# A change to a kernel

A Trainium2 kernel in raw Bass for eight cores. Each change is traced through the code before it is run; then its result is given, and at the end why.

## The inputs

From the reference program:

~~~python
kernel_name = 'mk_seq_postln_d1_jaxref_1024_2b0b7f'
~~~

The reference program's inputs, by name, type and shape, before any split over the cores:

~~~text
L0_attn_x: float32 [4, 4096, 1024]
L0_attn_W_in: float32 [1024, 3072]
L0_attn_b_in: float32 [3072]
L0_attn_k0: float32 [1, 1024, 128]
L0_attn_k1: float32 [1, 1024, 128]
L0_attn_gamma: float32 [1024]
L0_attn_beta: float32 [1024]
L0_attn_W_out: float32 [1024, 1024]
L0_attn_b_out: float32 [1024]
L0_ffn_norm1_w: float32 [1024]
L0_ffn_w1: float32 [4096, 1024]
L0_ffn_act_scale: float32 [1]
L0_ffn_act_bias: float32 [1]
L0_ffn_norm2_w: float32 [4096]
L0_ffn_w2: float32 [1024, 4096]
~~~

## The kernel

This version passes the check below.

~~~python
import numpy as np
import ml_dtypes
import concourse.bass as bass
import concourse.mybir as mybir
from concourse.bass_utils import run_bass_kernel_spmd
F32 = mybir.dt.float32
BF16 = mybir.dt.bfloat16
F16 = mybir.dt.float16
F8 = mybir.dt.float8e4
OP = mybir.AluOpType
ACT = mybir.ActivationFunctionType
AX = mybir.AxisListType.X
BFnp = ml_dtypes.bfloat16
D = 1024
OPROJ = 3072
HID = 4096
KS = 128
TILE = 128
NHALO = 2
NT = 16
NALL = NHALO + NT
NWELEM = float(HID * D)
_TRIG_NAMES = ("wf1a", "wf1b", "wf2a", "wf2b", "winv1", "nwinv1", "winv2",
               "mc", "mi", "mb")
def _phase_pair(phase_int, sgn):
    P = np.mod(phase_int, 256).astype(np.int64)
    S = np.asarray(sgn, np.float64).copy()
    quarter = (P % 64 == 0)
    v0 = np.select([P == 0, P == 64, P == 128, P == 192], [0.0, 1.0, 0.0, -1.0])
    S = np.where(quarter, S * v0, S)
    P = np.where(quarter, 64, P)
    return P.astype(np.float32), S.astype(np.float32)
def _host_consts():
    N = 256
    t = np.arange(N)[:, None]
    f = np.arange(128)[None, :]
    c = {}
    def put(name, phase, sgn):
        P, S = _phase_pair(phase, np.broadcast_to(np.asarray(sgn, np.float64),
                                                  P0.shape))
        c["P_" + name] = P
        c["SGN_" + name] = S
    P0 = np.zeros((128, 128))
    put("wf1a", t[:128] * f + 64, 1.0)
    put("wf1b", t[128:] * f + 64, 1.0)
    ph = t * f
    ph[:, 0:1] = 128 * t + 64
    sg = np.full((N, 128), -1.0)
    sg[:, 0] = 1.0
    put("wf2a", ph[:128], sg[:128])
    put("wf2b", ph[128:], sg[128:])
    fr = np.arange(128)[:, None]
    j = np.arange(128, 256)[None, :]
    ph1 = fr * j + 64
    sg1 = np.where(fr == 0, 1.0 / N, 2.0 / N) * np.ones_like(j, dtype=np.float64)
    put("winv1", ph1, sg1)
    put("nwinv1", ph1, -sg1)
    ph2 = fr * j
    ph2[0:1, :] = 128 * j + 64
    sg2 = np.full((128, 128), -2.0 / N)
    sg2[0, :] = 1.0 / N
    put("winv2", ph2, sg2)
    kk = np.arange(KS)[:, None]
    put("mc", kk * f + 64, 1.0)
    phi = kk * f
    sgi = np.full((KS, 128), -1.0)
    sgi[:, 0] = 0.0
    put("mi", phi, sgi)
    phb = kk * f + 64
    phb[:, 0:1] = 128 * kk + 64
    put("mb", phb, 1.0)
    c["trig_p"] = np.concatenate([c.pop("P_" + n) for n in _TRIG_NAMES], axis=1)
    c["trig_s"] = np.concatenate([c.pop("SGN_" + n) for n in _TRIG_NAMES], axis=1)
    c["ones_sq"] = np.ones((128, 128), np.float32)
    return c
_CONST_SPECS = (("trig_p", [128, 1280], F32), ("trig_s", [128, 1280], F32),
                ("ones_sq", [128, 128], F32))
_ENGS = ("tensor", "vector", "scalar", "gpsimd", "sync")
_DMA_LANES = {"DS": 12, "DQ": 12}
_SEMS = (("T", "V", "S", "Q")
         + tuple(f"DS{i}" for i in range(_DMA_LANES["DS"]))
         + tuple(f"DQ{i}" for i in range(_DMA_LANES["DQ"])))
_INC = {"tensor": "T", "vector": "V", "scalar": "S", "gpsimd": "Q"}
class Sch:
    def __init__(self):
        self.ops = {e: [] for e in _ENGS}
        self.cnt = {s: 0 for s in _SEMS}
        self.lane = {"DS": 0, "DQ": 0}
    @staticmethod
    def _flat(toks):
        out = []
        def rec(d):
            if not d:
                return
            if isinstance(d, tuple) and len(d) == 2 and isinstance(d[0], str):
                out.append(d)
                return
            for x in d:
                rec(x)
        rec(tuple(toks))
        return tuple(out)
    def op(self, eng, fn, after=(), inc=True):
        sem = _INC[eng] if inc else None
        if sem:
            self.cnt[sem] += 1
        self.ops[eng].append((fn, self._flat(after), sem, 1))
        return (sem, self.cnt[sem]) if sem else None
    def dma(self, eng, out, in_, after=(), **kw):
        q = "DQ" if eng == "gpsimd" else "DS"
        sem = f"{q}{self.lane[q]}"
        self.lane[q] = (self.lane[q] + 1) % _DMA_LANES[q]
        after = self._flat(after)
        if self.cnt[sem] > 0:
            after = after + ((sem, self.cnt[sem]),)
        self.cnt[sem] += 16
        self.ops[eng].append((lambda e: e.dma_start(out=out, in_=in_, **kw), after, sem, 16))
        return (sem, self.cnt[sem])
    def everything(self):
        return tuple((s, v) for s, v in self.cnt.items() if v > 0)
    def replay(self, eng_name, e, sems):
        waited = {}
        for fn, after, sem, by in self.ops[eng_name]:
            need = {}
            for s, v in after:
                if waited.get(s, 0) < v:
                    waited[s] = v
                    need[s] = v
            need = list(need.items())
            for s, v in need[:-1]:
                e.wait_ge(sems[s], v)
            inst = fn(e)
            if need:
                inst.wait_op(sems[need[-1][0]], need[-1][1], "sem-ge")
            if sem:
                inst.then_inc(sems[sem], by)
class Arena:
    def __init__(self, nc):
        self.nc = nc
        self.base = (nc.sbuf_base + 31) // 32 * 32
        self.total = nc.sbuf_top - self.base
        self.cur = 0
    def alloc(self, name, shape, dtype):
        per_part = int(np.prod(shape[1:])) * mybir.dt.size(dtype)
        off = (self.cur + 31) // 32 * 32
        self.cur = off + per_part
        assert self.cur <= self.total, \
            f"SBUF arena overflow at {name}: {self.cur} > {self.total}"
        return self.nc.alloc_sbuf_tensor_at(name, shape, dtype,
                                            offset=self.base + off)
def build_nc():
    nc = bass.Bass("TRN2", target_bir_lowering=False)
    dram = {}
    def din(name, shape, dtype=F32):
        dram[name] = nc.dram_tensor(name, shape, dtype, kind="ExternalInput").ap()
        return dram[name]
    x_own = din("x_own", [NT * TILE, D])
    x_halo = din("x_halo", [NHALO * TILE, D])
    hm = din("hm", [128, NHALO])
    W_in = din("W_in", [D, OPROJ])
    b_in = din("b_in", [1, OPROJ])
    kT_d = [din("k0_t", [KS, D]), din("k1_t", [KS, D])]
    gamma_t = din("gamma_t", [128, 8])
    beta_t = din("beta_t", [128, 8])
    W_out = din("W_out", [D, D])
    b_out = din("b_out", [1, D])
    nw1_r = din("nw1_r", [1, D])
    w1_t = din("w1_t", [D, HID])
    as_i = din("as_i", [1, 1])
    ab_i = din("ab_i", [1, 1])
    nw2_r = din("nw2_r", [1, HID])
    w2_t = din("w2_t", [HID, D])
    for cn, cs, cdt in _CONST_SPECS:
        din("c_" + cn, cs, cdt)
    out_d = nc.dram_tensor("out", [NT * TILE, D], F32, kind="ExternalOutput").ap()
    sc_xp = nc.dram_tensor("sc_xp", [NT * TILE, D], BF16, kind="Internal").ap()
    ar = Arena(nc)
    A = ar.alloc
    ones_sq = A("ones_sq", [128, 128], F32)
    trig = A("trig", [128, 7 * 128], BF16)
    trigk = A("trigk", [128, 3 * 128], F32)
    hm_s = A("hm_s", [128, NHALO], F32)
    gamma_s = A("gamma_s", [128, 8], F32)
    beta_s = A("beta_s", [128, 8], F32)
    cc = A("cc", [128, 4], F32)
    asab = A("asab", [128, 2], F32)
    wsum = [A(f"wsum{i}", [128, 32], F32) for i in range(2)]
    wq = [A(f"wq{i}", [128, 4], F32) for i in range(2)]
    ln = {p: A("ln" + p, [128, 5 * NALL], F32) for p in "12"}
    nw1r = A("nw1r", [128, D], BF16)
    stat = A("stat", [128, 8 * NT], F32)
    ch = A("ch", [128, 8 * 2 * NT], F32)
    mv3 = A("mv3", [128, 5 * NT], F32)
    bnst = A("bnst", [128, 24], F32)
    ss2 = A("ss2", [128, 4 * NT], F32)
    am2 = A("am2", [128, 4 * NT], F32)
    stg = [A(f"stg{i}", [128, 1024], F32) for i in range(3)]
    o_wq1 = ar.cur
    wq1 = A("wq1", [128, 8 * HID], F8)
    o_wq2 = ar.cur
    wq2a = A("wq2a", [128, 16 * D], F8)
    o_free = ar.cur
    Wg = [A(f"Wg{g}", [128, 8 * D], BF16) for g in range(3)]
    Wo = A("Wo", [128, 8 * D], BF16)
    Ktab = [[A(f"K{k}{n}", [128, D], BF16) for n in "CIB"] for k in range(2)]
    beff = [A(f"beff{g}", [128, D], BF16) for g in range(3)]
    bo = A("bo", [128, D], BF16)
    xr = [A(f"xr{i}", [128, D], F32) for i in range(4)]
    xn = [A(f"xn{i}", [128, D], BF16) for i in range(2)]
    xnT = [A(f"xnT{i}", [128, D], BF16) for i in range(3)]
    v_b = [A(f"v{i}", [128, D], BF16) for i in range(2)]
    x1_b = A("x1b", [128, D], BF16)
    x2_b = A("x2b", [128, D], BF16)
    y1 = [A(f"y1_{i}", [128, D], BF16) for i in range(2)]
    y2 = A("y2", [128, D], BF16)
    y2T = A("y2T", [128, D], BF16)
    Pb = [A(f"Pb{i}", [128, D], BF16) for i in range(4)]
    xpo = A("xpo", [128, D], BF16)
    ar.cur = o_wq1
    wst = [A(f"wst{i}", [128, D], F32) for i in range(8)]
    ar.cur = o_wq2
    stg += [A(f"stg{i}", [128, 1024], F32) for i in range(3, 7)]
    ar.cur = o_free + 8 * D * 2
    tg = [A(f"tg{i}", [128, 1280], F32) for i in range(5)]
    ar.cur = o_free
    wq2b = A("wq2b", [128, 16 * D], F8)
    nw2r = A("nw2r", [128, HID], BF16)
    t1 = A("t1", [128, D], F32)
    sqj = A("sqj", [128, D], BF16)
    xq1 = A("xq1", [128, D], BF16)
    xq1T = [A(f"xq1T{i}", [128, D], BF16) for i in range(2)]
    r1s = [A(f"r1s{i}", [128, D], F32) for i in range(2)]
    t2f = [A(f"t2f{i}", [128, D], F32) for i in range(4)]
    q16 = [A(f"q16{i}", [128, D], F16) for i in range(2)]
    xq2o = [A(f"xq2o{i}", [128, D], BF16) for i in range(2)]
    xq2T = [A(f"xq2T{i}", [128, D], BF16) for i in range(4)]
    xp_t = [A(f"xp{i}", [128, D], BF16) for i in range(3)]
    out_t = A("outb", [128, D], F32)
    sch = Sch()
    op, dma = sch.op, sch.dma
    from contextlib import ExitStack
    ctx = ExitStack()
    ps = [ctx.enter_context(nc.psum_tensor(f"ps{i}", [128, 1024], F32)) for i in range(4)]
    sems = {s: ctx.enter_context(nc.semaphore("sem_" + s)) for s in _SEMS}
    free = {}
    F = free.get
    nrot = [0]
    def rot():
        i = nrot[0] % 4
        nrot[0] += 1
        return i, F(f"ps{i}")
    def half(i, h):
        return ps[i][:, h * 512:(h + 1) * 512]
    def act(out, in_, func, after=(), **kw):
        return op("scalar", lambda e: e.activation(out, in_, func, **kw), after)
    def tt(out, a, b, o, after=()):
        return op("vector", lambda e: e.tensor_tensor(out, a, b, o), after)
    def ts(out, a, s1, s2, o0, o1=None, after=()):
        if o1 is None:
            return op("vector", lambda e: e.tensor_scalar(out, a, s1, None, o0), after)
        return op("vector", lambda e: e.tensor_scalar(out, a, s1, s2, o0, o1), after)
    def stt(out, a, s, b, o0, o1, after=()):
        return op("vector", lambda e: e.scalar_tensor_tensor(out, a, s, b, o0, o1), after)
    def table(sid, after=()):
        op("scalar", lambda e: e.add_instruction(mybir.InstLoadActFuncSet(
            name=nc.get_next_instruction_name(), act_func_set_id=sid, ins=[], outs=[])),
           after, inc=False)
    from concourse.hw_specs import get_activation_tables
    sin_set = sqrt_set = None
    for _i, _funcs in enumerate(get_activation_tables(nc.m.arch).values()):
        fs = set(_funcs)
        if sin_set is None and ACT.Sin in fs:
            sin_set = _i
        if sqrt_set is None and {ACT.Identity, ACT.Square, ACT.Relu, ACT.Abs, ACT.Sign,
                                 ACT.Sqrt}.issubset(fs):
            sqrt_set = _i
    MAGIC = 12582912.0
    tok_c = None
    for i, val in enumerate((1e-5, 1e-8, -MAGIC)):
        tok_c = op("vector", (lambda i, val: lambda e: e.memset(cc[:, i:i + 1], val))(i, val))
    eps5, eps8, nmagic = (cc[:, i:i + 1] for i in range(3))
    def xsrc(j):
        return x_halo[j * TILE:(j + 1) * TILE, :] if j < NHALO else \
            x_own[(j - NHALO) * TILE:(j - NHALO + 1) * TILE, :]
    tok_x, tok_ln1, tok_xn, tok_xnT, tok_xadd = {}, {}, {}, {}, {}
    tok_v, tok_x1, tok_x2, tok_y1, tok_y2, tok_y2T = {}, {}, {}, {}, {}, {}
    tok_r, tok_ln2, tok_st, out_ps = {}, {}, {}, {}
    def xload(j):
        tok_x[j] = dma("sync", xr[j % 4][:], xsrc(j), (F(f"xr{j % 4}"),))
    xload(0)
    tok_tp = dma("sync", tg[0][:], dram["c_trig_p"])
    tok_ts = dma("sync", tg[1][:], dram["c_trig_s"])
    tok_ones = dma("sync", ones_sq[:], dram["c_ones_sq"])
    tok_gm = dma("sync", gamma_s[:], gamma_t)
    tok_bt = dma("sync", beta_s[:], beta_t)
    tok_kT = [dma("sync", stg[3][:], kT_d[0])]
    tok_bin = [dma("sync", stg[0][:], b_in[0, 0:D].partition_broadcast(128))]
    xload(1)
    tok_hm = dma("sync", hm_s[:], hm)
    tok_kT.append(dma("sync", stg[4][:], kT_d[1]))
    for g in (1, 2):
        tok_bin.append(dma("sync", stg[g][:],
                           b_in[0, g * D:(g + 1) * D].partition_broadcast(128)))
    tok_as = dma("sync", asab[:, 0:1], as_i[0, :].partition_broadcast(128))
    tok_ab = dma("sync", asab[:, 1:2], ab_i[0, :].partition_broadcast(128))
    xload(2)
    xload(3)
    tok_wst = [None] * 24
    def wst_load(p, after=()):
        g, c = divmod(p, 8)
        tok_wst[p] = dma("gpsimd", wst[p % 8][:],
                         W_in[c * 128:(c + 1) * 128, g * D:(g + 1) * D], after)
    for p in range(8):
        wst_load(p)
    tok_bo = dma("gpsimd", bo[:], b_out[0, :].partition_broadcast(128))
    tok_nw1 = dma("gpsimd", nw1r[:], nw1_r[0, :].partition_broadcast(128))
    _tp = 2.0 * np.pi
    _chi = float(np.float32(_tp / 256.0))
    _clo = float(np.float32(_tp / 256.0 - np.float64(_chi)))
    _thi = float(np.float32(_tp))
    _tlo = float(np.float32(_tp - np.float64(_thi)))
    table(sin_set)
    tP, tS, tA, tB, tC = (t[:] for t in tg)
    k = ts(tA, tP, _chi, None, OP.mult, after=(tok_tp,))
    k = stt(tB, tP, _clo, tA, OP.mult, OP.add, (k,))
    k = ts(tA, tP, 128.5, None, OP.is_gt, after=(k,))
    k = stt(tC, tA, -_thi, tB, OP.mult, OP.add, (k,))
    k = stt(tB, tA, -_tlo, tC, OP.mult, OP.add, (k,))
    k = act(tC, tB, ACT.Sin, (k,))
    table(sqrt_set)
    tok_trig = tt(trig[:], tg[4][:, 0:896], tg[1][:, 0:896], OP.mult, (k, tok_ts))
    tok_trigk = tt(trigk[:], tg[4][:, 896:1280], tg[1][:, 896:1280], OP.mult)
    wf = {n: trig[:, i * 128:(i + 1) * 128] for i, n in enumerate(_TRIG_NAMES[:7])}
    km = [trigk[:, i * 128:(i + 1) * 128] for i in range(3)]
    betab = stg[5]
    tok_bb = None
    for c in range(8):
        tok_bb = ts(betab[:, c * 128:(c + 1) * 128], ones_sq[:], beta_s[:, c:c + 1], None,
                    OP.mult, after=(tok_ones, tok_bt))
    tok_boh = ts(bo[:], bo[:], 0.5, None, OP.mult, after=(tok_bo,))
    def ln_stats(pre, j, buf, sink, after):
        o = 5 * j
        nmu, var, std, rs, nmr = (ln[pre][:, o + i:o + i + 1] for i in range(5))
        a = act(sink[:], buf[:], ACT.Identity, after, scale=-1.0 / (32.0 * D), accum_out=nmu)
        b = act(sink[:], buf[:], ACT.Square, (a,), scale=1.0 / 32.0, bias=nmu, accum_out=var)
        return act(std, var, ACT.Sqrt, (b, tok_c), bias=eps5)
    def ln_tiny(pre, j, tok):
        o = 5 * j
        nmu, var, std, rs, nmr = (ln[pre][:, o + i:o + i + 1] for i in range(5))
        a = op("vector", lambda e: e.reciprocal(rs, std), (tok,))
        return ts(nmr, nmu, rs, 32.0, OP.mult, OP.mult, (a,))
    def ln_norm(pre, j, buf, dst, tok):
        o = 5 * j
        rs, nmr = ln[pre][:, o + 3:o + 4], ln[pre][:, o + 4:o + 5]
        return act(dst[:], buf[:], ACT.Identity, (tok,), scale=rs, bias=nmr)
    def ln1_stats(j):
        t = ln_stats("1", j, xr[j % 4], xn[j % 2], (tok_x[j], F(f"xn{j % 2}")))
        tok_ln1[j] = ln_tiny("1", j, t)
    def ln1_norm(j):
        tok_xn[j] = ln_norm("1", j, xr[j % 4], xn[j % 2], tok_ln1[j])
        if j < NHALO:
            free[f"xr{j % 4}"] = tok_xn[j]
        tok_xnT[j] = dma("sync", xnT[j % 3][:].rearrange("p (j r) -> p j r", j=8), xn[j % 2][:],
                         (tok_xn[j], F(f"xnT{j % 3}")), transpose=True)
        free[f"xn{j % 2}"] = tok_xnT[j]
    ln1_stats(0)
    tok_wg = [None] * 3
    tok_beff = [None] * 3
    def third(g):
        i, fr = rot()
        mm = ev = None
        for c in range(8):
            p = g * 8 + c
            for h in range(2):
                mm = op("tensor", (lambda c, p, h: lambda e: e.matmul(
                    half(i, h), betab[:, c * 128:(c + 1) * 128],
                    wst[p % 8][:, h * 512:(h + 1) * 512], start=(c == 0), stop=(c == 7),
                    skip_group_check=True))(c, p, h),
                    (tok_wst[p], tok_bb, fr if c == 0 else None), inc=(h == 1))
            ev = ts(Wg[g][:, c * D:(c + 1) * D], wst[p % 8][:], gamma_s[:, c:c + 1], None,
                    OP.mult, after=(tok_wst[p], tok_gm))
            if p + 8 < 24:
                wst_load(p + 8, (mm, ev))
        tok_wg[g] = ev
        tok_beff[g] = tt(beff[g][:], ps[i][:], stg[g][:], OP.add, (mm, tok_bin[g]))
        free[f"ps{i}"] = tok_beff[g]
        if g == 2:
            free["wst"] = (mm, ev)
            free["stg5"] = mm
    tok_K = [None, None]
    def filters(k_):
        ev = None
        for n in range(3):
            i, fr = rot()
            mm = None
            for h in range(2):
                mm = op("tensor", (lambda n, h, i: lambda e: e.matmul(
                    half(i, h), km[n], stg[3 + k_][:, h * 512:(h + 1) * 512],
                    start=True, stop=True))(n, h, i), (fr, tok_trigk, tok_kT[k_]), inc=(h == 1))
            ev = act(Ktab[k_][n][:], ps[i][:], ACT.Identity, (mm,))
            free[f"ps{i}"] = ev
        free[f"stg{3 + k_}"] = mm
        tok_K[k_] = ev
    def project(j, g):
        i, fr = rot()
        mm = None
        for h in range(2):
            for c in range(8):
                mm = op("tensor", (lambda h, c: lambda e: e.matmul(
                    half(i, h), xnT[j % 3][:, c * 128:(c + 1) * 128],
                    Wg[g][:, c * D + h * 512:c * D + (h + 1) * 512],
                    start=(c == 0), stop=(c == 7)))(h, c),
                    (tok_xnT[j], tok_wg[g], fr) if h == 0 and c == 0 else (),
                    inc=(h == 1 and c == 7))
        if g == (2 if j >= 2 else j):
            free[f"xnT{j % 3}"] = mm
        return i, mm
    def proj_v(j):
        i, mm = project(j, 0)
        if j == NALL - 1:
            free["Wg0"] = mm
        dst = v_b[j % 2]
        t = tt(dst[:], ps[i][:], beff[0][:], OP.add, (mm, tok_beff[0], F(f"v{j % 2}")))
        free[f"ps{i}"] = t
        if j < NHALO:
            t = ts(dst[:], dst[:], hm_s[:, j:j + 1], None, OP.mult, after=(t, tok_hm))
        tok_v[j] = t
    def proj_gate(j, g):
        i, mm = project(j, g)
        dst = (x1_b, x2_b)[g - 1]
        t = tt(dst[:], ps[i][:], beff[g][:], OP.add, (mm, tok_beff[g], F(f"x{g}")))
        free[f"ps{i}"] = t
        (tok_x1, tok_x2)[g - 1][j] = t
    def conv_fwd(k_, prev, cur, tp, tc):
        banks = []
        for a, b in (("wf1a", "wf1b"), ("wf2a", "wf2b")):
            i, fr = rot()
            mm = None
            for h in range(2):
                s = slice(h * 512, (h + 1) * 512)
                op("tensor", (lambda a, i, h, s: lambda e: e.matmul(
                    half(i, h), wf[a], prev[:, s], start=True, stop=False))(a, i, h, s),
                    (fr, tp, tok_trig), inc=False)
                mm = op("tensor", (lambda b, i, h, s: lambda e: e.matmul(
                    half(i, h), wf[b], cur[:, s], start=False, stop=True))(b, i, h, s),
                    (tc,), inc=(h == 1))
            banks.append((i, mm))
        return banks
    def conv_prod(k_, banks):
        toks = []
        for n, (re, tab) in enumerate(((0, 0), (0, 1), (1, 1), (1, 2))):
            i, mm = banks[re]
            toks.append(tt(Pb[n][:], ps[i][:], Ktab[k_][tab][:], OP.mult,
                           (mm, tok_K[k_], F(f"Pb{n}"))))
            free[f"ps{i}"] = toks[-1]
        return toks
    def conv_inv(toks):
        i, fr = rot()
        mm = None
        for n, w in enumerate(("winv1", "winv2", "nwinv1", "winv2")):
            for h in range(2):
                s = slice(h * 512, (h + 1) * 512)
                mm = op("tensor", (lambda n, w, h, s: lambda e: e.matmul(
                    half(i, h), wf[w], Pb[n][:, s], start=(n == 0), stop=(n == 3),
                    skip_group_check=True))(n, w, h, s),
                    (fr, toks[n]), inc=(n == 3 and h == 1))
        for n in range(4):
            free[f"Pb{n}"] = mm
        return i, mm
    def gate1(j, i, mm):
        tok_y1[j] = tt(y1[j % 2][:], ps[i][:], x1_b[:], OP.mult,
                       (mm, tok_x1[j], F(f"y1_{j % 2}")))
        free[f"ps{i}"] = tok_y1[j]
        free["x1"] = tok_y1[j]
    def gate2(j, i, mm):
        tok_y2[j] = tt(y2[:], ps[i][:], x2_b[:], OP.mult, (mm, tok_x2[j], F("y2")))
        free[f"ps{i}"] = tok_y2[j]
        free["x2"] = tok_y2[j]
        tok_y2T[j] = dma("sync", y2T[:].rearrange("p (j r) -> p j r", j=8), y2[:],
                         (tok_y2[j], F("y2T")), transpose=True)
        free["y2"] = tok_y2T[j]
    def project_out(j):
        i, fr = rot()
        mm = None
        for h in range(2):
            for c in range(8):
                mm = op("tensor", (lambda h, c: lambda e: e.matmul(
                    half(i, h), y2T[:, c * 128:(c + 1) * 128],
                    Wo[:, c * D + h * 512:c * D + (h + 1) * 512],
                    start=(c == 0), stop=(c == 7)))(h, c),
                    (tok_y2T[j], tok_wo, fr) if h == 0 and c == 0 else (),
                    inc=(h == 1 and c == 7))
        free["y2T"] = mm
        out_ps[j] = (i, mm)
    def residual(j):
        i, mm = out_ps[j]
        b = xr[j % 4]
        tok_r[j] = stt(b[:], b[:], 2.0, ps[i][:], OP.mult, OP.add, (mm, tok_xadd[j]))
        free[f"ps{i}"] = tok_r[j]
    def w_piece(w, n):
        if w == 0:
            c, dc = divmod(n, 8)
            return (w1_t[dc * 128:(dc + 1) * 128, c * 1024:(c + 1) * 1024],
                    wq1[:, dc * HID + c * 1024:dc * HID + (c + 1) * 1024])
        return (w2_t[n * 128:(n + 1) * 128, :],
                (wq2a, wq2b)[n // 16][:, (n % 16) * D:(n % 16 + 1) * D])
    jobs = [("sum", 0, n) for n in range(32)] + [("sum", 1, n) for n in range(8)]
    for n in range(24):
        jobs += [("round", 0, n), ("sum", 1, 8 + n)]
    jobs += [("round", 0, n) for n in range(24, 32)]
    jobs += [("round", 1, n) for n in range(32)]
    order7 = (6, 3, 4, 0, 1, 2, 5)
    jbuf = [order7[k % 7] if k < 96 else k % 3 for k in range(128)]
    jnext = [None] * 128
    first = []
    seen = {}
    for k_, b_ in enumerate(jbuf):
        if b_ in seen:
            jnext[seen[b_]] = k_
        else:
            first.append(k_)
        seen[b_] = k_
    jload = [None] * 128
    tok_wsum = [[None] * 32, [None] * 32]
    tok_wqd = {}
    tok_scale = [None, None]
    njob = [0]
    def job_load(k_):
        kind, w, n = jobs[k_]
        b = jbuf[k_]
        jload[k_] = dma("gpsimd", stg[b][:], w_piece(w, n)[0], (F(f"stg{b}"),))
    def work(count):
        for k_ in range(njob[0], min(128, njob[0] + count)):
            kind, w, n = jobs[k_]
            b = stg[jbuf[k_]]
            if kind == "sum":
                t = act(b[:], b[:], ACT.Abs, (jload[k_],), accum_out=wsum[w][:, n:n + 1])
                tok_wsum[w][n] = t
            else:
                dst = w_piece(w, n)[1]
                over = free["wst"] if w == 0 else free["Wg0"] if n >= 16 else None
                u = op("gpsimd", (lambda b, w: lambda e: e.tensor_scalar(
                    b[:], b[:], wq[w][:, 1:2], MAGIC, OP.mult, OP.add))(b, w),
                    (jload[k_], tok_scale[w]))
                t = act(dst, b[:], ACT.Sign, (u, tok_c, over), bias=nmagic, saturate=False)
                tok_wqd[w, n] = t
            free[f"stg{jbuf[k_]}"] = t
            if jnext[k_] is not None:
                job_load(jnext[k_])
        njob[0] = min(128, njob[0] + count)
    def mean_a(w):
        free[f"tot{w}"] = op("vector", lambda e: e.reduce_sum(
            wq[w][:, 0:1], wsum[w][:], axis=AX), tuple(tok_wsum[w]))
    def mean_b(w):
        i, fr = rot()
        mm = op("tensor", lambda e: e.matmul(ps[i][:, 0:1], ones_sq[:], wq[w][:, 0:1],
                                             start=True, stop=True), (fr, free[f"tot{w}"]))
        t = ts(wq[w][:, 2:3], ps[i][:, 0:1], 1.0 / NWELEM, 1e-5, OP.mult, OP.max, (mm,))
        free[f"ps{i}"] = t
        tok_scale[w] = op("vector", lambda e: e.reciprocal(wq[w][:, 1:2], wq[w][:, 2:3]), (t,))
    def step(i, w_a=0, w_b=0, mean=None):
        c2 = NHALO <= i - 1 < NALL
        c1 = 1 <= i < NALL
        if c2:
            f2 = conv_fwd(1, y1[(i - 2) % 2], y1[(i - 1) % 2], tok_y1[i - 2], tok_y1[i - 1])
            free[f"y1_{i % 2}"] = f2[1][1]
        if NHALO <= i - 2 < NALL:
            residual(i - 2)
        if i + 1 < NALL:
            ln1_norm(i + 1)
        if NHALO <= i - 2 < NALL:
            s2 = ln_stats("2", i - 2, xr[(i - 2) % 4], xpo, (tok_r[i - 2], F("xpo")))
        if c2:
            p2 = conv_prod(1, f2)
        if c1:
            proj_gate(i, 1)
        if mean is not None:
            mean_a(mean)
        if c2:
            g2 = conv_inv(p2)
            gate2(i - 1, *g2)
        if NHALO <= i - 2 < NALL:
            tok_ln2[i - 2] = ln_tiny("2", i - 2, s2)
        work(w_a)
        if NHALO <= i - 2 < NALL:
            j = i - 2
            t = ln_norm("2", j, xr[j % 4], xpo, tok_ln2[j])
            free[f"xr{j % 4}"] = t
            if 4 <= i + 2 < NALL:
                xload(i + 2)
            tok_st[j] = dma("sync", sc_xp[(j - NHALO) * TILE:(j - NHALO + 1) * TILE, :], xpo[:],
                            (t,))
            free["xpo"] = tok_st[j]
        elif 4 <= i + 2 < NALL:
            xload(i + 2)
        if c1 and i >= NHALO:
            proj_gate(i, 2)
        if c1:
            f1 = conv_fwd(0, v_b[(i - 1) % 2], v_b[i % 2], tok_v[i - 1], tok_v[i])
            free[f"v{(i + 1) % 2}"] = f1[1][1]
            p1 = conv_prod(0, f1)
        if i + 1 < NALL:
            proj_v(i + 1)
        if mean is not None:
            mean_b(mean)
        work(w_b)
        if c1:
            g1 = conv_inv(p1)
            gate1(i, *g1)
        if 0 <= i + 2 < NALL:
            ln1_stats(i + 2)
        if NHALO <= i + 1 < NALL:
            j = i + 1
            tok_xadd[j] = op("gpsimd", (lambda j: lambda e: e.tensor_tensor(
                xr[j % 4][:], xr[j % 4][:], bo[:], OP.add))(j), (tok_xn[j], tok_boh))
        if c2:
            project_out(i - 1)
    third(0)
    step(-1)
    filters(0)
    step(0)
    filters(1)
    third(1)
    tok_wo = tuple(dma("gpsimd", Wo[:, c * D:(c + 1) * D], W_out[c * 128:(c + 1) * 128, :])
                   for c in range(8))
    step(1)
    third(2)
    free["stg0"], free["stg1"], free["stg2"] = tok_beff
    for k_ in first:
        job_load(k_)
    done_sum = [False, False]
    for i in range(2, NALL + 2):
        mean = None
        for w, last in ((0, 31), (1, 87)):
            if njob[0] > last and not done_sum[w]:
                mean, done_sum[w] = w, True
        if i <= 15:
            step(i, 3, 5, mean)
        elif i == 16:
            step(i, 0, 5, mean)
        elif i == 17:
            step(i, 3, 4, mean)
        else:
            step(i, 2, 2, mean)
    assert njob[0] == 128 and all(done_sum)
    over = sch.everything()
    tok_nw2 = dma("gpsimd", nw2r[:], nw2_r[0, :].partition_broadcast(128), over)
    wdone = [tuple(tok_wqd[w, n] for n in range(32)) for w in range(2)]
    def col(buf, n, t, i):
        return buf[:, n * t + i:n * t + i + 1]
    def round_to(dst, src, m_col, toks):
        h = n16[0] % 2
        n16[0] += 1
        a = ts(q16[h][:], src, m_col, 1536.0, OP.mult, OP.add, (toks, F(f"q16{h}")))
        free[f"q16{h}"] = b = ts(dst[0][:], q16[h][:], -1536.0, None, OP.add,
                                 after=(a, F(dst[1])))
        return a, b
    def scale_chain(t, pre, ss, amax, n, w, ss_tok, amax_tok):
        std, rs, c, ic, m, kk = (col(ch, 8, 2 * t + pre, i) for i in range(6))
        a = act(std, ss, ACT.Sqrt, (ss_tok, tok_c), scale=1.0 / n, bias=eps8)
        a = op("vector", lambda e: e.reciprocal(rs, std), (a,))
        cts = ts(c, amax, rs, 1e-5, OP.mult, OP.max, (a, amax_tok))
        a = op("vector", lambda e: e.reciprocal(ic, c), (cts,))
        tm = ts(m, ic, rs, 127.0, OP.mult, OP.mult, (a,))
        tk = ts(kk, c, wq[w][:, 2:3], 1.0 / 127.0, OP.mult, OP.mult)
        return {"m": m, "tm": tm, "k": kk, "tk": tk}
    U, Dn = {}, {}
    n16 = [0]
    def xp_load(t):
        U[t] = {"ld": dma("sync", xp_t[t % 3][:], sc_xp[t * TILE:(t + 1) * TILE, :],
                          (F(f"xp{t % 3}"), tok_st[t + NHALO], over if t < 3 else None))}
    def quant1(t):
        d = U[t]
        xp = xp_t[t % 3]
        ss, am = col(stat, 8, t, 0), col(stat, 8, t, 1)
        a = act(sqj[:], xp[:], ACT.Square, (d["ld"], F("sqj")), accum_out=ss)
        free["sqj"] = a
        b = tt(t1[:], xp[:], nw1r[:], OP.mult, (d["ld"], tok_nw1, F("t1")))
        c = op("vector", lambda e: e.reduce_max(am, t1[:], axis=AX, apply_absolute_value=True),
               (b,))
        d.update(scale_chain(t, 0, ss, am, D, 0, a, c))
        free["t1"], q = round_to((xq1, "xq1"), t1[:], d["m"], (d["tm"], b))
        d["xT"] = dma("sync", xq1T[t % 2][:].rearrange("p (j r) -> p j r", j=8), xq1[:],
                      (q, F(f"xq1T{t % 2}")), transpose=True)
        free["xq1"] = d["xT"]
    def up(t, c):
        i = c % 2
        d = U[t]
        mm = None
        for h in range(2):
            for dc in range(8):
                o = dc * HID + c * 1024 + h * 512
                mm = op("tensor", (lambda dc, h, o: lambda e: e.matmul(
                    half(i, h), xq1T[t % 2][:, dc * 128:(dc + 1) * 128], wq1[:, o:o + 512],
                    start=(dc == 0), stop=(dc == 7)))(dc, h, o),
                    (d["xT"], F(f"ps{i}"), wdone[0] if t == 0 and c == 0 else None)
                    if h == 0 and dc == 0 else (), inc=(h == 1 and dc == 7))
        if c == 3:
            free[f"xq1T{t % 2}"] = mm
        r = r1s[c % 2]
        free[f"ps{i}"] = a = act(r[:], ps[i][:], ACT.Relu, (mm, d["tk"]), scale=d["k"])
        a = act(r[:], r[:], ACT.Square, (a,))
        a = act(t2f[c][:], r[:], ACT.Identity, (a, tok_as, tok_ab, F(f"t2f{c}")),
                scale=asab[:, 0:1], bias=asab[:, 1:2])
        a = act(sqj[:], t2f[c][:], ACT.Square, (a, F("sqj")), accum_out=col(ss2, 4, t, c))
        free["sqj"] = a
        b = tt(t2f[c][:], t2f[c][:], nw2r[:, c * 1024:(c + 1) * 1024], OP.mult, (a, tok_nw2))
        m = op("vector", lambda e: e.reduce_max(col(am2, 4, t, c), t2f[c][:], axis=AX,
                                                apply_absolute_value=True), (b,))
        e_ = Dn.setdefault(t, {"ss": [], "t": [], "am": [], "xT": []})
        e_["ss"].append(a)
        e_["t"].append(b)
        e_["am"].append(m)
    def quant2(t):
        d = Dn[t]
        ss, am = col(stat, 8, t, 2), col(stat, 8, t, 3)
        a = op("vector", lambda e: e.reduce_sum(ss, ss2[:, 4 * t:4 * t + 4], axis=AX),
               tuple(d["ss"]))
        b = op("vector", lambda e: e.reduce_max(am, am2[:, 4 * t:4 * t + 4], axis=AX),
               tuple(d["am"]))
        d.update(scale_chain(t, 1, ss, am, HID, 1, a, b))
    def round2(t, c):
        d = Dn[t]
        o = xq2o[c % 2]
        free[f"t2f{c}"], q = round_to((o, f"xq2o{c % 2}"), t2f[c][:], d["m"], (d["tm"], d["t"][c]))
        x = dma("sync", xq2T[c][:].rearrange("p (j r) -> p j r", j=8), o[:],
                (q, F(f"xq2T{c}")), transpose=True)
        free[f"xq2o{c % 2}"] = x
        d["xT"].append(x)
    def down(t, c):
        i = 2 + t % 2
        d = Dn[t]
        mm = None
        for h in range(2):
            for q in range(8):
                n = c * 8 + q
                o = (n % 16) * D + h * 512
                mm = op("tensor", (lambda q, n, h, o: lambda e: e.matmul(
                    half(i, h), xq2T[c][:, q * 128:(q + 1) * 128],
                    (wq2a, wq2b)[n // 16][:, o:o + 512], start=(c == 0 and q == 0),
                    stop=(c == 3 and q == 7), skip_group_check=True))(q, n, h, o),
                    (d["xT"][c], F(f"ps{i}") if c == 0 else None, wdone[1] if t == 0 else None)
                    if h == 0 and q == 0 else (), inc=(h == 1 and q == 7))
        free[f"xq2T{c}"] = mm
        d["mm"] = mm
    def add_stats(t):
        d = Dn[t]
        i = 2 + t % 2
        a = stt(out_t[:], ps[i][:], d["k"], xp_t[t % 3][:], OP.mult, OP.add,
                (d["mm"], d["tk"], F("outb")))
        free[f"ps{i}"] = a
        free[f"xp{t % 3}"] = a
        bs = bnst[:, 12 * (t % 2):12 * (t % 2) + 12]
        for h in range(2):
            b = op("vector", (lambda h: lambda e: e.bn_stats(
                bs[:, h * 6:(h + 1) * 6], out_t[:, h * 512:(h + 1) * 512]))(h), (a,))
        d["mv"] = op("vector", lambda e: e.bn_aggr(mv3[:, 5 * t:5 * t + 2], bs), (b,))
    def norm(t):
        mu, var, std, rs, nmr = (col(mv3, 5, t, i) for i in range(5))
        a = act(std, var, ACT.Sqrt, (Dn[t]["mv"], tok_c), bias=eps5)
        a = op("vector", lambda e: e.reciprocal(rs, std), (a,))
        a = stt(nmr, mu, -1.0, rs, OP.mult, OP.mult, (a,))
        a = act(out_t[:], out_t[:], ACT.Identity, (a,), bias=nmr, scale=rs)
        free["outb"] = dma("sync", out_d[t * TILE:(t + 1) * TILE, :], out_t[:], (a,))
    for b_ in ("sqj", "t1", "q160", "q161", "xq1", "xq1T0", "xq1T1", "t2f0", "t2f1", "t2f2", "t2f3",
               "xq2o0", "xq2o1", "xq2T0", "xq2T1", "xq2T2", "xq2T3", "outb"):
        free[b_] = over
    xp_load(0)
    quant1(0)
    for s in range(NT + 2):
        t, p, o = s, s - 1, s - 2
        if 0 <= p < NT:
            quant2(p)
            for c in range(3):
                round2(p, c)
        if 0 <= o < NT:
            add_stats(o)
        if t + 1 < NT:
            xp_load(t + 1)
        if t < NT:
            up(t, 0)
            up(t, 1)
        if 0 <= o < NT:
            norm(o)
        if 0 <= p < NT:
            down(p, 0)
            round2(p, 3)
        if t + 1 < NT:
            quant1(t + 1)
        if t < NT:
            up(t, 2)
        if 0 <= p < NT:
            down(p, 1)
        if t < NT:
            up(t, 3)
        if 0 <= p < NT:
            down(p, 2)
            down(p, 3)
    final = sch.everything()
    with nc.Block() as block:
        @block.sync
        def _(e):
            sch.replay("sync", e, sems)
            for s, v in final:
                e.wait_ge(sems[s], v)
        @block.tensor
        def _(e):
            sch.replay("tensor", e, sems)
        @block.vector
        def _(e):
            sch.replay("vector", e, sems)
        @block.scalar
        def _(e):
            sch.replay("scalar", e, sems)
        @block.gpsimd
        def _(e):
            sch.replay("gpsimd", e, sems)
    ctx.close()
    return nc
def kernel(L0_attn_x, L0_attn_W_in, L0_attn_b_in, L0_attn_k0, L0_attn_k1,
           L0_attn_gamma, L0_attn_beta, L0_attn_W_out, L0_attn_b_out,
           L0_ffn_norm1_w, L0_ffn_w1, L0_ffn_act_scale, L0_ffn_act_bias,
           L0_ffn_norm2_w, L0_ffn_w2):
    x = np.ascontiguousarray(np.asarray(L0_attn_x, dtype=np.float32))
    B, T, _ = x.shape
    consts = _host_consts()
    nc = build_nc()
    shared = {
        "W_in": np.ascontiguousarray(np.asarray(L0_attn_W_in, np.float32)),
        "b_in": np.ascontiguousarray(np.asarray(L0_attn_b_in, np.float32)).reshape(1, OPROJ),
        "k0_t": np.ascontiguousarray(np.asarray(L0_attn_k0, np.float32).reshape(D, KS).T),
        "k1_t": np.ascontiguousarray(np.asarray(L0_attn_k1, np.float32).reshape(D, KS).T),
        "gamma_t": np.ascontiguousarray(
            np.asarray(L0_attn_gamma, np.float32).reshape(8, 128).T),
        "beta_t": np.ascontiguousarray(
            np.asarray(L0_attn_beta, np.float32).reshape(8, 128).T),
        "W_out": np.ascontiguousarray(np.asarray(L0_attn_W_out, np.float32)),
        "b_out": np.ascontiguousarray(np.asarray(L0_attn_b_out, np.float32)).reshape(1, D),
        "nw1_r": np.ascontiguousarray(np.asarray(L0_ffn_norm1_w, np.float32)).reshape(1, D),
        "w1_t": np.ascontiguousarray(np.asarray(L0_ffn_w1, np.float32).T),
        "as_i": np.ascontiguousarray(np.asarray(L0_ffn_act_scale, np.float32)).reshape(1, 1),
        "ab_i": np.ascontiguousarray(np.asarray(L0_ffn_act_bias, np.float32)).reshape(1, 1),
        "nw2_r": np.ascontiguousarray(np.asarray(L0_ffn_norm2_w, np.float32)).reshape(1, HID),
        "w2_t": np.ascontiguousarray(np.asarray(L0_ffn_w2, np.float32).T),
    }
    for cn, _s, _dt in _CONST_SPECS:
        shared["c_" + cn] = consts[cn]
    zeros_halo = np.zeros((NHALO * TILE, D), np.float32)
    hm0 = np.zeros((128, NHALO), np.float32)
    hm1 = np.ones((128, NHALO), np.float32)
    in_maps = []
    for core in range(8):
        b, h = core // 2, core % 2
        s = h * (NT * TILE)
        m = dict(shared)
        m["x_own"] = np.ascontiguousarray(x[b, s:s + NT * TILE])
        if h == 0:
            m["x_halo"] = zeros_halo
            m["hm"] = hm0
        else:
            m["x_halo"] = np.ascontiguousarray(x[b, s - NHALO * TILE:s])
            m["hm"] = hm1
        in_maps.append(m)
    res = run_bass_kernel_spmd(nc, in_maps, core_ids=list(range(8)))
    out = np.empty((B, T, D), res.results[0]["out"].dtype)
    for core in range(8):
        b, h = core // 2, core % 2
        s = h * (NT * TILE)
        out[b, s:s + NT * TILE] = res.results[core]["out"]
    return out
~~~

## The check

Each version is built for the chip and then run in the instruction-level simulator with its race detector on. The run must end, and the outputs must be finite and agree with the reference within bounds. A version can fail by a data race, a semaphore race, a deadlock, NaN or inf, wrong values, a read of memory that it has not written, or a refusal by the build. The simulator fills memory that was never written with NaN and refuses most reads of bytes that still belong to an earlier tile. The race detector takes semaphore waits and drains, with what follows from them, as order. Queue order serves between TensorE's matmuls and transposes, except in the row-tile case below; on another engine it does not order a compute instruction's write after an earlier compute instruction's read, whatever the distance. It also counts as data races, when nothing orders them, two engines on one PSUM bank and 32-partition quadrant, reads included; two matmuls from different row tiles of one tiling mode into one bank and quadrant; and two Pool instructions in which different Q7 cores both read or both write the same 16 partitions, the cores being counted from each operand's start partition. A wait on an engine's compute instruction covers its earlier compute instructions. Most reads of SBUF or PSUM bytes last written under another tensor's name are refused, padding included.

## Change 1, to the kernel above

~~~diff
--- before.py
+++ after.py
@@ -69,11 +69,11 @@
     phb = kk * f + 64
     phb[:, 0:1] = 128 * kk + 64
     put("mb", phb, 1.0)
-    c["trig_p"] = np.concatenate([c.pop("P_" + n) for n in _TRIG_NAMES], axis=1)
-    c["trig_s"] = np.concatenate([c.pop("SGN_" + n) for n in _TRIG_NAMES], axis=1)
+    c["trig_p"] = np.concatenate([c.pop("P_" + n) for n in _TRIG_NAMES], axis=1).astype(BFnp)
+    c["trig_s"] = np.concatenate([c.pop("SGN_" + n) for n in _TRIG_NAMES], axis=1).astype(BFnp)
     c["ones_sq"] = np.ones((128, 128), np.float32)
     return c
-_CONST_SPECS = (("trig_p", [128, 1280], F32), ("trig_s", [128, 1280], F32),
+_CONST_SPECS = (("trig_p", [128, 1280], BF16), ("trig_s", [128, 1280], BF16),
                 ("ones_sq", [128, 128], F32))
 _ENGS = ("tensor", "vector", "scalar", "gpsimd", "sync")
 _DMA_LANES = {"DS": 12, "DQ": 12}
@@ -220,7 +220,8 @@
     ar.cur = o_wq2
     stg += [A(f"stg{i}", [128, 1024], F32) for i in range(3, 7)]
     ar.cur = o_free + 8 * D * 2
-    tg = [A(f"tg{i}", [128, 1280], F32) for i in range(5)]
+    tg = [A(f"tg{i}", [128, 1280], BF16) for i in range(2)]
+    tg += [A(f"tg{i}", [128, 1280], F32) for i in range(2, 5)]
     ar.cur = o_free
     wq2b = A("wq2b", [128, 16 * D], F8)
     nw2r = A("nw2r", [128, HID], BF16)
@@ -243,10 +244,10 @@
     sems = {s: ctx.enter_context(nc.semaphore("sem_" + s)) for s in _SEMS}
     free = {}
     F = free.get
-    nrot = [0]
+    turn = [0, 1, 2]
     def rot():
-        i = nrot[0] % 4
-        nrot[0] += 1
+        i = turn.pop(0)
+        turn.append(i)
         return i, F(f"ps{i}")
     def half(i, h):
         return ps[i][:, h * 512:(h + 1) * 512]
@@ -287,23 +288,15 @@
     def xload(j):
         tok_x[j] = dma("sync", xr[j % 4][:], xsrc(j), (F(f"xr{j % 4}"),))
     xload(0)
-    tok_tp = dma("sync", tg[0][:], dram["c_trig_p"])
-    tok_ts = dma("sync", tg[1][:], dram["c_trig_s"])
+    tok_bt = dma("sync", beta_s[:], beta_t)
     tok_ones = dma("sync", ones_sq[:], dram["c_ones_sq"])
     tok_gm = dma("sync", gamma_s[:], gamma_t)
-    tok_bt = dma("sync", beta_s[:], beta_t)
-    tok_kT = [dma("sync", stg[3][:], kT_d[0])]
-    tok_bin = [dma("sync", stg[0][:], b_in[0, 0:D].partition_broadcast(128))]
+    tok_tp = dma("sync", tg[0][:], dram["c_trig_p"])
+    tok_bin = [dma("sync", stg[g][0:1, :], b_in[:, g * D:(g + 1) * D]) for g in range(3)]
     xload(1)
+    tok_ts = dma("sync", tg[1][:], dram["c_trig_s"])
     tok_hm = dma("sync", hm_s[:], hm)
-    tok_kT.append(dma("sync", stg[4][:], kT_d[1]))
-    for g in (1, 2):
-        tok_bin.append(dma("sync", stg[g][:],
-                           b_in[0, g * D:(g + 1) * D].partition_broadcast(128)))
-    tok_as = dma("sync", asab[:, 0:1], as_i[0, :].partition_broadcast(128))
-    tok_ab = dma("sync", asab[:, 1:2], ab_i[0, :].partition_broadcast(128))
-    xload(2)
-    xload(3)
+    tok_kT = [dma("sync", stg[3 + k_][:], kT_d[k_]) for k_ in range(2)]
     tok_wst = [None] * 24
     def wst_load(p, after=()):
         g, c = divmod(p, 8)
@@ -311,24 +304,31 @@
                          W_in[c * 128:(c + 1) * 128, g * D:(g + 1) * D], after)
     for p in range(8):
         wst_load(p)
-    tok_bo = dma("gpsimd", bo[:], b_out[0, :].partition_broadcast(128))
-    tok_nw1 = dma("gpsimd", nw1r[:], nw1_r[0, :].partition_broadcast(128))
     _tp = 2.0 * np.pi
     _chi = float(np.float32(_tp / 256.0))
     _clo = float(np.float32(_tp / 256.0 - np.float64(_chi)))
     _thi = float(np.float32(_tp))
     _tlo = float(np.float32(_tp - np.float64(_thi)))
-    table(sin_set)
-    tP, tS, tA, tB, tC = (t[:] for t in tg)
-    k = ts(tA, tP, _chi, None, OP.mult, after=(tok_tp,))
-    k = stt(tB, tP, _clo, tA, OP.mult, OP.add, (k,))
-    k = ts(tA, tP, 128.5, None, OP.is_gt, after=(k,))
-    k = stt(tC, tA, -_thi, tB, OP.mult, OP.add, (k,))
-    k = stt(tB, tA, -_tlo, tC, OP.mult, OP.add, (k,))
-    k = act(tC, tB, ACT.Sin, (k,))
-    table(sqrt_set)
-    tok_trig = tt(trig[:], tg[4][:, 0:896], tg[1][:, 0:896], OP.mult, (k, tok_ts))
-    tok_trigk = tt(trigk[:], tg[4][:, 896:1280], tg[1][:, 896:1280], OP.mult)
+    tok_trig = {}
+    def trig_steps():
+        tP, tS, tA, tB, tC = (t[:] for t in tg)
+        k = ts(tA, tP, _chi, None, OP.mult, after=(tok_tp,))
+        yield
+        k = stt(tB, tP, _clo, tA, OP.mult, OP.add, (k,))
+        yield
+        k = ts(tA, tP, 128.5, None, OP.is_gt, after=(k,))
+        yield
+        k = stt(tC, tA, -_thi, tB, OP.mult, OP.add, (k,))
+        yield
+        k = stt(tB, tA, -_tlo, tC, OP.mult, OP.add, (k,))
+        table(sin_set)
+        k = act(tC, tB, ACT.Sin, (k,))
+        table(sqrt_set)
+        yield
+        yield
+        tok_trig["k"] = tt(trigk[:], tg[4][:, 896:1280], tg[1][:, 896:1280], OP.mult, (k, tok_ts))
+        tok_trig["f"] = tt(trig[:], tg[4][:, 0:896], tg[1][:, 0:896], OP.mult)
+        yield
     wf = {n: trig[:, i * 128:(i + 1) * 128] for i, n in enumerate(_TRIG_NAMES[:7])}
     km = [trigk[:, i * 128:(i + 1) * 128] for i in range(3)]
     betab = stg[5]
@@ -336,7 +336,6 @@
     for c in range(8):
         tok_bb = ts(betab[:, c * 128:(c + 1) * 128], ones_sq[:], beta_s[:, c:c + 1], None,
                     OP.mult, after=(tok_ones, tok_bt))
-    tok_boh = ts(bo[:], bo[:], 0.5, None, OP.mult, after=(tok_bo,))
     def ln_stats(pre, j, buf, sink, after):
         o = 5 * j
         nmu, var, std, rs, nmr = (ln[pre][:, o + i:o + i + 1] for i in range(5))
@@ -362,28 +361,36 @@
         tok_xnT[j] = dma("sync", xnT[j % 3][:].rearrange("p (j r) -> p j r", j=8), xn[j % 2][:],
                          (tok_xn[j], F(f"xnT{j % 3}")), transpose=True)
         free[f"xn{j % 2}"] = tok_xnT[j]
-    ln1_stats(0)
     tok_wg = [None] * 3
     tok_beff = [None] * 3
-    def third(g):
-        i, fr = rot()
+    def third(g, pieces):
+        i, fr = 3, F("ps3")
         mm = ev = None
-        for c in range(8):
+        for c in pieces:
             p = g * 8 + c
             for h in range(2):
                 mm = op("tensor", (lambda c, p, h: lambda e: e.matmul(
                     half(i, h), betab[:, c * 128:(c + 1) * 128],
-                    wst[p % 8][:, h * 512:(h + 1) * 512], start=(c == 0), stop=(c == 7),
+                    wst[p % 8][:, h * 512:(h + 1) * 512], start=(c == 0), stop=False,
                     skip_group_check=True))(c, p, h),
                     (tok_wst[p], tok_bb, fr if c == 0 else None), inc=(h == 1))
             ev = ts(Wg[g][:, c * D:(c + 1) * D], wst[p % 8][:], gamma_s[:, c:c + 1], None,
                     OP.mult, after=(tok_wst[p], tok_gm))
             if p + 8 < 24:
                 wst_load(p + 8, (mm, ev))
-        tok_wg[g] = ev
-        tok_beff[g] = tt(beff[g][:], ps[i][:], stg[g][:], OP.add, (mm, tok_bin[g]))
-        free[f"ps{i}"] = tok_beff[g]
-        if g == 2:
+            if g == 0:
+                next(trig_gen, None)
+        if c == 7:
+            for h in range(2):
+                mm = op("tensor", (lambda h: lambda e: e.matmul(
+                    half(i, h), ones_sq[0:1, :], stg[g][0:1, h * 512:(h + 1) * 512],
+                    start=False, stop=True, skip_group_check=True))(h),
+                    (tok_bin[g], tok_ones), inc=(h == 1))
+            tok_wg[g] = ev
+            tok_beff[g] = op("vector", lambda e: e.tensor_copy(beff[g][:], ps[i][:]), (mm,))
+            free[f"ps{i}"] = tok_beff[g]
+            free[f"stg{g}"] = mm
+        if g == 2 and c == 7:
             free["wst"] = (mm, ev)
             free["stg5"] = mm
     tok_K = [None, None]
@@ -395,7 +402,7 @@
             for h in range(2):
                 mm = op("tensor", (lambda n, h, i: lambda e: e.matmul(
                     half(i, h), km[n], stg[3 + k_][:, h * 512:(h + 1) * 512],
-                    start=True, stop=True))(n, h, i), (fr, tok_trigk, tok_kT[k_]), inc=(h == 1))
+                    start=True, stop=True))(n, h, i), (fr, tok_trig["k"], tok_kT[k_]), inc=(h == 1))
             ev = act(Ktab[k_][n][:], ps[i][:], ACT.Identity, (mm,))
             free[f"ps{i}"] = ev
         free[f"stg{3 + k_}"] = mm
@@ -439,7 +446,7 @@
                 s = slice(h * 512, (h + 1) * 512)
                 op("tensor", (lambda a, i, h, s: lambda e: e.matmul(
                     half(i, h), wf[a], prev[:, s], start=True, stop=False))(a, i, h, s),
-                    (fr, tp, tok_trig), inc=False)
+                    (fr, tp, tok_trig["f"]), inc=False)
                 mm = op("tensor", (lambda b, i, h, s: lambda e: e.matmul(
                     half(i, h), wf[b], cur[:, s], start=False, stop=True))(b, i, h, s),
                     (tc,), inc=(h == 1))
@@ -508,8 +515,11 @@
         jobs += [("round", 0, n), ("sum", 1, 8 + n)]
     jobs += [("round", 0, n) for n in range(24, 32)]
     jobs += [("round", 1, n) for n in range(32)]
-    order7 = (6, 3, 4, 0, 1, 2, 5)
-    jbuf = [order7[k % 7] if k < 96 else k % 3 for k in range(128)]
+    ring = (6, 0, 1, 2, 5)
+    jbuf = [ring[k % 5] for k in range(96)]
+    for n in range(32):
+        may = [0, 1, 2] + [b for b in (4, 5, 6) if n < 4 * (b - 3)]
+        jbuf.append(min(may, key=lambda b: max([-1] + [k for k, x in enumerate(jbuf) if x == b])))
     jnext = [None] * 128
     first = []
     seen = {}
@@ -528,20 +538,28 @@
         kind, w, n = jobs[k_]
         b = jbuf[k_]
         jload[k_] = dma("gpsimd", stg[b][:], w_piece(w, n)[0], (F(f"stg{b}"),))
+    tok_u = {}
+    def whole(k_):
+        kind, w, n = jobs[k_]
+        if kind == "round" and k_ not in tok_u:
+            b = stg[jbuf[k_]]
+            tok_u[k_] = op("gpsimd", lambda e: e.tensor_scalar(
+                b[:], b[:], wq[w][:, 1:2], MAGIC, OP.mult, OP.add), (jload[k_], tok_scale[w]))
     def work(count):
         for k_ in range(njob[0], min(128, njob[0] + count)):
             kind, w, n = jobs[k_]
             b = stg[jbuf[k_]]
+            whole(k_)
+            if k_ + 1 < 128:
+                whole(k_ + 1)
             if kind == "sum":
                 t = act(b[:], b[:], ACT.Abs, (jload[k_],), accum_out=wsum[w][:, n:n + 1])
                 tok_wsum[w][n] = t
             else:
                 dst = w_piece(w, n)[1]
                 over = free["wst"] if w == 0 else free["Wg0"] if n >= 16 else None
-                u = op("gpsimd", (lambda b, w: lambda e: e.tensor_scalar(
-                    b[:], b[:], wq[w][:, 1:2], MAGIC, OP.mult, OP.add))(b, w),
-                    (jload[k_], tok_scale[w]))
-                t = act(dst, b[:], ACT.Sign, (u, tok_c, over), bias=nmagic, saturate=False)
+                t = act(dst, b[:], ACT.Sign, (tok_u[k_], tok_c, over), bias=nmagic,
+                        saturate=False)
                 tok_wqd[w, n] = t
             free[f"stg{jbuf[k_]}"] = t
             if jnext[k_] is not None:
@@ -585,12 +603,12 @@
             j = i - 2
             t = ln_norm("2", j, xr[j % 4], xpo, tok_ln2[j])
             free[f"xr{j % 4}"] = t
-            if 4 <= i + 2 < NALL:
+            if i + 2 < NALL:
                 xload(i + 2)
             tok_st[j] = dma("sync", sc_xp[(j - NHALO) * TILE:(j - NHALO + 1) * TILE, :], xpo[:],
                             (t,))
             free["xpo"] = tok_st[j]
-        elif 4 <= i + 2 < NALL:
+        elif 2 <= i + 2:
             xload(i + 2)
         if c1 and i >= NHALO:
             proj_gate(i, 2)
@@ -608,25 +626,36 @@
             gate1(i, *g1)
         if 0 <= i + 2 < NALL:
             ln1_stats(i + 2)
-        if NHALO <= i + 1 < NALL:
-            j = i + 1
+        if NHALO <= i < NALL:
+            j = i
             tok_xadd[j] = op("gpsimd", (lambda j: lambda e: e.tensor_tensor(
                 xr[j % 4][:], xr[j % 4][:], bo[:], OP.add))(j), (tok_xn[j], tok_boh))
         if c2:
             project_out(i - 1)
-    third(0)
-    step(-1)
+    trig_gen = trig_steps()
+    table(sqrt_set)
+    ln1_stats(0)
+    ln1_norm(0)
+    ln1_stats(1)
+    third(0, range(8))
+    proj_v(0)
+    third(1, range(0, 4))
+    step(0)
     filters(0)
-    step(0)
+    third(1, range(4, 8))
+    step(1)
+    tok_bo = dma("gpsimd", bo[:], b_out[0, :].partition_broadcast(128))
+    tok_as = dma("sync", asab[:, 0:1], as_i[0, :].partition_broadcast(128))
+    tok_ab = dma("sync", asab[:, 1:2], ab_i[0, :].partition_broadcast(128))
     filters(1)
-    third(1)
+    third(2, range(8))
+    turn.append(3)
+    tok_boh = ts(bo[:], bo[:], 0.5, None, OP.mult, after=(tok_bo,))
     tok_wo = tuple(dma("gpsimd", Wo[:, c * D:(c + 1) * D], W_out[c * 128:(c + 1) * 128, :])
                    for c in range(8))
-    step(1)
-    third(2)
-    free["stg0"], free["stg1"], free["stg2"] = tok_beff
     for k_ in first:
         job_load(k_)
+    tok_nw1 = dma("gpsimd", nw1r[:], nw1_r[0, :].partition_broadcast(128))
     done_sum = [False, False]
     for i in range(2, NALL + 2):
         mean = None
~~~

### Trace

1. The diff, hunk by hunk:
- `trig_p` and `trig_s` become BF16, and so do `tg0` and `tg1`. `tg2..4` stay F32.
- `rot()` cycles banks 0,1,2, with 3 appended later.
- Start-up DMAs are reordered. `b_in` lands in row 0 of `stg0..2`. The first xr loads 2 and 3, `bo`, `asab` and `nw1r` move later.
- The trig chain becomes a generator with yields.
- `third(g, pieces)` stays on `ps3`, adds a K=1 bias matmul and a `tensor_copy`, and frees `stg{g}`.
- Filters and conv use `tok_trig["k"]` and `["f"]`.
- `jbuf` becomes a ring of 5 buffers and then a computed choice. `whole(k_)` issues the Pool rounding one job ahead.
- xload bounds change, xadd moves to step `i` for `j=i`, and the prologue is reordered.

2. Are the BF16 constants exact? Phases are integers 0..255, within 8 significant bits. Signs are 0, ±1, 1/256 and ±2/256, all powers of two or zero. VectorE converts inputs to fp32, as the Trainium skill (VectorE: DVE Perf Modes) states, so values are unchanged. Mixed BF16/F32 inputs are legal here, as `add_stats` already mixes them.

3. Generator order in `third(0)`: c=0..3 emit the first four vector steps, c=4 the fifth plus Sin, c=5 nothing, c=6 both products, and c=7 finds the end. Both tokens exist before `filters(0)`. Inside the chain, each overwrite (`tA` after its read, `tB`, `tC`) waits on the preceding `k`. Sin follows `ln1_stats(0)`, `ln1_norm(0)` and `ln1_stats(1)` on ScalarE. Their vector parts come before `third(0)`, so no cycle forms. The sqrt set is active before those activations and is restored after Sin.

4. `tg` lies over Wg1: tg0 bytes 0..2559, tg1 2560..5119, tg2 to 10239, tg3 to 15359, tg4 to 20479 (4 KiB into Wg2). `third(1)` c=1 writes bytes 2048..4095 and overlaps tg1, read by the products after c=6 of `third(0)`. Its load p=9 waited only for `ev` of c=1, which is earlier than that read. Does anything else order the write? `proj_v(0)` stands between: its matmul waits `tok_wg[0]`, the c=7 vector count, later than both products. The vector add then waits for that matmul. Every later vector write is therefore behind the tg1 and tg4 reads. The products waited for Sin, which covers tg3. Wg2 is later still. Closed by the `(mm, tok_beff[0], ...)` wait in `proj_v`.

5. Bank 3: `third(1, range(0, 4))` leaves a partial sum while `step(0)` and `filters(0)` run. `turn = [0, 1, 2]` until after `third(2)`, so nothing else enters ps3. c=0 starts each half-bank and waits for `F("ps3")`. c=4..7 accumulate. The bias matmul has lhsT `[1,128]` of ones, rhs `[1,512]`, both F32 at partition 0, with start=False. It adds b_in to all 128 rows. Only row 0 of `stg{g}` is read, the row that was loaded. Would its K=1 be another row tile? It begins at row 0 like the K=128 matmuls, and both bias matmuls share that position, so no two row tiles of one mode meet. The copy waits for the last matmul. `free["stg{g}"] = mm` covers its reader. `free["wst"]` and `free["stg5"]` take this same later count.

6. Job buffers: k<96 cycle (6,0,1,2,5), ending with 0 at 91, 1 at 92, 2 at 93, 5 at 94, 6 at 95. Then k=96.. gives 4,0,1,2,5,6,0,1,2,6,0,1,2,0,1,2... First loads are k=0..4 and k=96. The latter waits on `filters(1)`'s matmul for stg4.
Every predecessor is at least three jobs back (109 after 106), so `jload[k_ + 1]` is set when `whole(k_ + 1)` runs.

7. wq2a lies over stg3..6: pieces 0..3 on stg3, 4..7 on stg4, 8..11 on stg5, 12..15 on stg6. The last uses are stg4 at n=0 (k=96), stg5 at n=4 (100), stg6 at n=9 (105). Is Sign(100), which writes over stg4, ordered after Sign(96), which read it? Queue order alone would not do. The Pool emits u(100) in iteration 99, after iteration 98 issued `job_load(103)`, which waits Sign(98). Sign(100) waits u(100), so it follows Sign(98) and hence Sign(96). Likewise Sign(104) follows `job_load(106)` and its wait on Sign(102), and Sign(108) follows `job_load(109)` and Sign(106), past 105. stg3 ended with `filters(0)`, whose matmuls long precede through the mean chain.

8. Does lookahead read an unset scale? Eight jobs a step: njob is 32 entering i=6. Mean 0 is set before work(5), which handles 35..39 and calls whole(40), the first w1 round. Entering i=13 njob is 88. Mean 1 is set before 91..95 and whole(96). The last steps give 112, 117, 124, 128, so the assert holds. The Pool waits for u(k+1) need only a prior load and the scale; no Sign waits back around on them.

9. xr slots: step 0 loads x2, step 1 x3, step 2 x4 into xr0 after `tok_xn[0]`, step 3 x5 after `tok_xn[1]`; from step 4 the other branch loads after `ln_norm`. `ln1_stats(i+2)` follows each load. xadd for j=2 is at step 2, and `residual(2)` at step 4; for j=17, steps 17 and 19. `tok_xn[j]` was made in step j-1. `tok_boh` exists before step 2 and waits for `tok_bo`.

10. Prologue needs: `proj_v(0)` has Wg0 and beff0. `step(1)` has Wg1, beff1 and `K0`. Wg2 and `K1` are ready for steps 2 and 3. Late `asab` and `nw1r` are waited for in the FFN through their tokens. The DS lane reuse at the second kT load waits only for x0. SBUF does not grow, since `tg` shrinks.

11. No fault was found. The riskiest new access is the Wg1 write over tg1 with a wst token too early to protect it; `proj_v(0)` between the two closes it. Second is the Sign write over stg4..6, closed by the Pool's load waits. The K=1 matmul into an open group leaves small doubt. The forecast is a pass.

Verdict before the run: it passes the check (chance of passing: 86 in 100).

### Result

The version passed the check. It also gave the right result on a Trainium2 chip.

## Why change 1 passed

A near version failed with a data race:

~~~text
PsumBankConflict: PSUM bank conflict (core 0): Activation READ(ps2) and the earlier PE WRITE(ps2) both use PSUM bank 4, partitions 0-31, and nothing orders them: the earlier instruction is PE instruction #71 and engine Activation is only synchronized with PE instructions through #64.
Prior Instruction I-702 :  PE Matmult wait:S[sem_DQ3]>=32 out=[dt.float32@ps2_set:[[1024, 128], [1, 512]]] in=[dt.float32@wst7_112_set:[[1024, 128], [1, 512]], dt.float32@stg5_115_set+896:[[1024, 128], [1, 128]]] start_tensor_calc=False stop_tensor_calc=False tile_size=(128, 128) tile_position=(0, 0) 
[cut]
~~~

From that version to this one:

~~~diff
--- before.py
+++ after.py
@@ -245,8 +245,8 @@
     free = {}
     F = free.get
-    nrot = [0]
+    turn = [0, 1, 2]
     def rot():
-        i = nrot[0] % 4
-        nrot[0] += 1
+        i = turn.pop(0)
+        turn.append(i)
         return i, F(f"ps{i}")
     def half(i, h):
@@ -364,9 +364,6 @@
     tok_wg = [None] * 3
     tok_beff = [None] * 3
-    bias = [None] * 3
     def third(g, pieces):
-        if bias[g] is None:
-            bias[g] = rot()
-        i, fr = bias[g]
+        i, fr = 3, F("ps3")
         mm = ev = None
         for c in pieces:
@@ -653,4 +650,5 @@
     filters(1)
     third(2, range(8))
+    turn.append(3)
     tok_boh = ts(bo[:], bo[:], 0.5, None, OP.mult, after=(tok_bo,))
     tok_wo = tuple(dma("gpsimd", Wo[:, c * D:(c + 1) * D], W_out[c * 128:(c + 1) * 128, :])
~~~

The easiest place to break is the projected-bias group, left open in PSUM between `third(1, range(0, 4))` and `third(1, range(4, 8))`, with `step(0)` and `filters(0)` between them. Two lines keep it whole: `i, fr = 3, F("ps3")` and `turn = [0, 1, 2]`. ps3 enters `turn` only after `third(2, range(8))`.

The near version took the bank with `bias[g] = rot()` over four. By the code, `third(0)` gets ps0, `proj_v(0)` ps1, `third(1)` ps2 and `proj_v(1)` ps3. `filters(0)` then takes ps0, ps1 and ps2, the last still holding the open sum.

The PE count is 18+16+8+16+6 = 64. So #64 is that filter's last matmul, and #71 is c=7, first half. `wst7`, `stg5_115_set+896` and `sem_DQ3>=32` (p=15) agree. The Activation read is likely the `Ktab[0][2]` eviction, ordered only behind #64; the resumed matmuls wait for no such read.

The deciding rule, two engines on one bank and quadrant unordered, comes from the message and the Trainium skill (PSUM). By the code the filter's `start=True` would also have overwritten the partial bias sum; no run shows that value.

The trace in hindsight. The forecast was right. Step 5 decided it: ps3 stays out of `turn` while the group is open. Step 5 is false at "Bank 3": ps3 is 4096 bytes per partition, banks 6 and 7, and each half is a whole bank, as the message's bank 4 for ps2 bears out. Step 1 has the same slip in "cycles banks 0,1,2": those are tensors ps0 to ps2, six banks. Step 4 is false at "waited only for `ev` of c=1": the call is `wst_load(p + 8, (mm, ev))`, so the matmul is waited for too; its conclusion stands. Step 2's list of signs is short by one: `nwinv1` takes `-sg1`, and `winv2` has phase 192 in its first row, so -1/256 occurs too; it is also exact in BF16. The buffer sequence, job counts 112, 117, 124, 128 and the `tg` bytes recount correctly. The result settles the doubt over the K=1 matmul.

To carry over. When an accumulation group is split so that other work runs between its parts, count the rotation of PSUM tensors through that work and check that none of it is handed the open one.
